# A change to a kernel

A Trainium2 kernel in raw Bass. Each change is traced through the code before it is run; then its result is given, and at the end why.

## The inputs

From the reference program:

~~~python
kernel_name = 'mk_cond_resid_d2_seqx_r4_fd4b69'
_drawn_inputs = setup_inputs
def setup_inputs(seed: int=0):
    np.random.seed(seed)
    _w = jnp.asarray
    def _rec_inputs():
        import jax
        import jax.numpy as jnp
        _rk = jax.random.key(seed)
        x = -0.000125 + 0.9999 * jax.random.normal(jax.random.fold_in(_rk, 1), (4, 512, 256), jnp.float32)
        _lenS = 512 - jax.random.randint(jax.random.fold_in(_rk, 7), (4,), 0, max(1, 512 // 4) + 1, jnp.int32)
        _lenS2 = 512 - jax.random.randint(jax.random.fold_in(_rk, 8), (4,), 0, max(1, 512 // 4) + 1, jnp.int32)
        cond_1024 = 0.00513981 + 1.0024 * jax.random.normal(jax.random.fold_in(_rk, 11), (4, 256), jnp.float32)
        return (x, cond_1024)
    x, cond_1024 = _rec_inputs()
    def _L0_cond_setup():
        import jax, jax.numpy as jnp
        import numpy as np
        IN_FEATURES = 256
        OUT_FEATURES = 256
        BATCH = 32
        SEQ = 256
        EPS = 1e-08
        key = jax.random.key(seed)
        k1, k2, k3 = jax.random.split(key, 3)
        Efou = jax.random.normal(k1, (BATCH, SEQ, IN_FEATURES), dtype=jnp.float32)
        y = jax.random.normal(k2, (BATCH, IN_FEATURES), dtype=jnp.float32)
        weight = jax.random.normal(k3, (IN_FEATURES, OUT_FEATURES), dtype=jnp.float32)
        return {'Efou': Efou, 'y': y, 'weight': weight}
    _L0_cond_all = _L0_cond_setup()
    _L0_cond_in = {k: v for k, v in _L0_cond_all.items() if k in ('weight',)}
    del _L0_cond_all
    def _L1_cond_setup():
        import jax, jax.numpy as jnp
        import numpy as np
        N, T, D, H = (128, 128, 256, 256)
        key = jax.random.key(seed)
        k1, k2, k3, k4 = jax.random.split(key, 4)
        x = jax.random.normal(k1, (N, T, D), dtype=jnp.float32)
        h0 = jax.random.normal(k2, (N, H), dtype=jnp.float32)
        Wx = jax.random.normal(k3, (D, H), dtype=jnp.float32) / np.sqrt(D)
        Wh = jax.random.normal(k4, (H, H), dtype=jnp.float32) / np.sqrt(H)
        b = jnp.zeros((H,), dtype=jnp.float32)
        return {'x': x, 'h0': h0, 'Wx': Wx, 'Wh': Wh, 'b': b}
    _L1_cond_all = _L1_cond_setup()
    _L1_cond_in = {k: v for k, v in _L1_cond_all.items() if k in ('Wx', 'Wh', 'b')}
    del _L1_cond_all
    return {'x': x, 'cond_1024': cond_1024, 'L0_cond_weight': _L0_cond_in['weight'], 'L1_cond_Wx': _L1_cond_in['Wx'], 'L1_cond_Wh': _L1_cond_in['Wh'], 'L1_cond_b': _L1_cond_in['b']}
def setup_inputs(seed=0):
    import zlib
    import numpy as np
    out = dict(_drawn_inputs(seed))
    spreads = {'L1_cond_b': (0.0, 0.1)}
    factors = {}
    for name, (base, spread) in spreads.items():
        noise = np.random.default_rng([zlib.crc32(name.encode()), seed]).standard_normal(out[name].shape)
        drawn = base * np.exp(spread * noise) if base else spread * noise
        out[name] = jnp.asarray(drawn.astype(out[name].dtype))
    for name, factor in factors.items():
        out[name] = (out[name] * factor).astype(out[name].dtype)
    return out
~~~

## The kernel

This version passes the check below.

~~~python
from contextlib import ExitStack
import concourse.bass as bass
from concourse import mybir
F32 = mybir.dt.float32
BF16 = mybir.dt.bfloat16
ALU = mybir.AluOpType
ACT = mybir.ActivationFunctionType
P = 128
Q = 32
QUADS = P // Q
BANK = 512
EPS = 1e-8
DMA = 16
L = 16
HL = L // 2
FILL = 512
WAIT_FILL = 64
X_TRANSPOSE = 0
LINEAR = (5, 6)
OUT_TRANSPOSE = (7, 8)
INPUT = (9, 10)
LATE = 2
LOAD_AT = 2
STORE_AT = 10
def build_cond_residual_rnn(nc, x, cond, w0, wx, wh, bias, out):
    B, T, D = x.shape
    HALVES = D // P
    BLOCKS = T // L
    N = B * L
    SLOTS = L // 2
    assert HALVES == 2 and D == HALVES * P and T == BLOCKS * L and BLOCKS >= 4 and N <= P
    EARLY = SLOTS - LATE // 2
    assert X_TRANSPOSE < LOAD_AT < LINEAR[0] and LINEAR[-1] < OUT_TRANSPOSE[0] and INPUT[-1] < L - 3
    assert OUT_TRANSPOSE[-1] <= HL < INPUT[0] and OUT_TRANSPOSE[-1] < STORE_AT
    ctx = ExitStack()
    with ctx:
        def sb(name, shape, dtype=F32):
            return ctx.enter_context(nc.sbuf_tensor(name, shape, dtype))
        def bank(name, count=1):
            return ctx.enter_context(nc.psum_tensor(name, [P, count * BANK], F32))
        def sem(name):
            return ctx.enter_context(nc.semaphore(name))
        w0_sb = sb("w0_sb", [P, HALVES, D])
        wx_sb = sb("wx_sb", [P, HALVES, D])
        wh_sb = sb("wh_sb", [P, HALVES, D])
        w0_sq = sb("w0_sq", [P, HALVES, D])
        bias_t = sb("bias_t", [P, HALVES])
        ident = sb("ident", [P, P])
        zeros = sb("zeros", [P, BANK], BF16)
        cond_rows = sb("cond_rows", [B, D])
        ys = sb("ys", [P, HALVES, B])
        ys_sq = sb("ys_sq", [P, HALVES, B])
        energy = sb("energy", [P, HALVES, B])
        minus_half = sb("minus_half", [P, HALVES, B])
        demod = sb("demod", [P, HALVES, B])
        tanh_probe = sb("tanh_probe", [1, 1])
        x_rows = sb("x_rows", [N, 2, D])
        out_rows = sb("out_rows", [N, D])
        x_t = sb("x_t", [P, HALVES, B, L])
        xs_t = sb("xs_t", [P, HALVES, B, L])
        lin_t = sb("lin_t", [P, HALVES, B, L])
        x2_next = sb("x2_next", [P, HALVES, B, L])
        x2_now = sb("x2_now", [P, HALVES, B, L])
        h_t = sb("h_t", [P, HALVES, L * B])
        sum_t = sb("sum_t", [P, HALVES, B, L])
        z_all = bank("z_all", 2 * HALVES)
        rows_ps = bank("rows_ps")
        lin_ps = bank("lin_ps")
        input_ps = bank("input_ps")
        idle_ps = bank("idle_ps")
        xt_ps, out_ps = rows_ps[:, 0:HALVES * N], rows_ps[0:N, HALVES * N:HALVES * N + D]
        cond_ps = lin_ps[:, 0:HALVES * B]
        energy_ps = input_ps[:, 0:HALVES * B]
        def z_columns(parity, half, lo, hi):
            at = (parity * HALVES + half) * BANK
            return z_all[:, at + lo:at + hi]
        cond_loaded = sem("cond_loaded")
        w0_loaded = sem("w0_loaded")
        wx_loaded = sem("wx_loaded")
        wh_loaded = sem("wh_loaded")
        bias_loaded = sem("bias_loaded")
        x_first_loaded = sem("x_first_loaded")
        zeros_set = sem("zeros_set")
        out_cleared = sem("out_cleared")
        ident_zeroed = sem("ident_zeroed")
        ident_ready = sem("ident_ready")
        minus_half_set = sem("minus_half_set")
        tanh_loaded = sem("tanh_loaded")
        cond_transposed = sem("cond_transposed")
        ys_ready = sem("ys_ready")
        ys_sq_ready = sem("ys_sq_ready")
        w0_sq_ready = sem("w0_sq_ready")
        energy_summed = sem("energy_summed")
        energy_ready = sem("energy_ready")
        demod_ready = sem("demod_ready")
        z_opened = sem("z_opened")
        lin_first_ready = sem("lin_first_ready")
        z_ready = [sem("z0_ready"), sem("z1_ready")]
        h_ready = [sem("h0_ready"), sem("h1_ready")]
        z_seeded = [sem("z_even_seeded"), sem("z_odd_seeded")]
        z_last_seeded = [sem("z_even_last_seeded"), sem("z_odd_last_seeded")]
        x_loaded = sem("x_loaded")
        xs_ready = sem("xs_ready")
        x_t_ready = sem("x_t_ready")
        x2_ready = sem("x2_ready")
        sum_ready = sem("sum_ready")
        x_transposed = sem("x_transposed")
        lin_summed = sem("lin_summed")
        lin_ready = sem("lin_ready")
        x2_kept = sem("x2_kept")
        input_summed = sem("input_summed")
        out_transposed = sem("out_transposed")
        out_rows_ready = sem("out_rows_ready")
        out_stored = sem("out_stored")
        def turns(engine, first, step):
            return nc.Fori(first, first + BLOCKS * step, step, engines=(engine.engine,))
        def token_rows(dram, t0):
            return dram[:, bass.ds(t0, L), :]
        def split_rows(w):
            return w.rearrange("(k p) n -> p k n", p=P)
        block_ctx = ctx.enter_context(nc.Block())
        @block_ctx.sync
        def _(sp):
            def load_rows(slot, t0, loaded):
                return sp.dma_start(x_rows[:, slot, :], token_rows(x, t0)).then_inc(loaded, DMA)
            sp.dma_start(cond_rows[:], cond).then_inc(cond_loaded, DMA)
            load_rows(1, 0, x_first_loaded)
            sp.dma_start(bias_t[:], bias.rearrange("(h p) -> p h", p=P), allow_slow_non_contiguous=True).then_inc(bias_loaded, DMA)
            load_rows(0, L, x_loaded)
            def load(i):
                sp.wait_ge(x_transposed, i + 2)
                sp.wait_ge(z_ready[0], i * L + LOAD_AT + 1)
                load_rows(0, min(i + 2, BLOCKS - 1) * L, x_loaded)
            def store(i):
                sp.wait_ge(out_rows_ready, i + 2)
                if i < BLOCKS - 1:
                    sp.wait_ge(z_ready[0], (i + 1) * L + STORE_AT + 1)
                sp.dma_start(token_rows(out, i * L), out_rows[:]).then_inc(out_stored, DMA)
            load(0)
            for i in range(1, BLOCKS - 1):
                load(i)
                store(i - 1)
            store(BLOCKS - 2)
            store(BLOCKS - 1)
            sp.wait_ge(out_stored, DMA * (BLOCKS + 2))
        @block_ctx.gpsimd
        def _(pool):
            nc.gpsimd.memset(ident[:], 0.0).then_inc(ident_zeroed, 1)
            nc.gpsimd.memset(minus_half[:], -0.5).then_inc(minus_half_set, 1)
            pool.wait_ge(ident_zeroed, 1)
            nc.gpsimd.affine_select(out=ident[:], in_=ident[:], compare_op=ALU.not_equal, fill=1.0,
                                    base=0, pattern=[[-1, P]], channel_multiplier=1).then_inc(ident_ready, 1)
            nc.gpsimd.memset(h_t[:, :, HL * B:(L - 1) * B], 0.0).then_inc(out_cleared, 1)
            nc.gpsimd.memset(x2_now[:, :, :, HL:L], 0.0).then_inc(out_cleared, 1)
            nc.gpsimd.memset(sum_t[:, :, :, 0:HL], 0.0).then_inc(out_cleared, 1)
            nc.gpsimd.memset(out_rows[0:1, 0:1], 0.0).then_inc(out_stored, 2 * DMA)
            pool.wait_ge(minus_half_set, 1)
            pool.wait_ge(energy_ready, 1)
            nc.gpsimd.tensor_tensor(demod[:], energy[:], minus_half[:], ALU.pow).then_inc(demod_ready, 1)
        @block_ctx.tensor
        def _(pe):
            def stream_zeros(columns):
                while columns > 0:
                    n = min(columns, BANK)
                    nc.tensor.matmul(idle_ps[0:Q, 0:n], zeros[:, 0:Q], zeros[:, 0:n], start=True, stop=True,
                                     tile_position=(0, 0))
                    columns -= n
            def transpose_x(slot):
                for half in range(HALVES):
                    last = nc.tensor.transpose(xt_ps[:, half * N:(half + 1) * N],
                                               x_rows[:, slot, half * P:(half + 1) * P], ident[0:N, 0:N])
                last.then_inc(x_transposed, 1)
            def transpose_out(half):
                return nc.tensor.transpose(out_ps[:, half * P:(half + 1) * P],
                                           sum_t[:, half].rearrange("p b t -> p (b t)"), ident[:])
            def by_tiles(dst, weights, half, moving, **flags):
                for q in range(QUADS):
                    at = half * P + Q * q
                    last = nc.tensor.matmul(dst[Q * q:Q * (q + 1), :], weights[:, at:at + Q], moving,
                                            tile_position=(0, Q * q), **flags)
                return last
            def piece_of_product(dst, weights, tokens, half, k, **flags):
                flags = flags or dict(start=(k == 0), stop=(k == HALVES - 1))
                return by_tiles(dst[:, half * N:(half + 1) * N], weights[:, k], half,
                                tokens[:, k].rearrange("p b t -> p (b t)"), **flags)
            PIECES = [(half, k) for half in range(HALVES) for k in range(HALVES)]
            pe.wait_ge(zeros_set, 1)
            for half in range(HALVES):
                for parity in range(2):
                    last = by_tiles(z_columns(parity, half, 0, SLOTS * B), zeros, 0, zeros[:, 0:SLOTS * B],
                                    start=True, stop=True)
            last.then_inc(z_opened, 1)
            stream_zeros(1024)
            pe.wait_ge(ident_ready, 1)
            pe.wait_ge(cond_loaded, DMA)
            for k in range(HALVES):
                last = nc.tensor.transpose(cond_ps[:, k * B:(k + 1) * B], cond_rows[:, k * P:(k + 1) * P],
                                           ident[0:B, 0:B])
            last.then_inc(cond_transposed, 1)
            stream_zeros(512)
            pe.wait_ge(ys_sq_ready, 1)
            pe.wait_ge(w0_sq_ready, HALVES)
            for half in range(HALVES):
                for k in range(HALVES):
                    last = by_tiles(energy_ps[:, half * B:(half + 1) * B], w0_sq[:, k], half, ys_sq[:, k],
                                    start=(k == 0), stop=(k == HALVES - 1))
            last.then_inc(energy_summed, 1)
            pe.wait_ge(x_first_loaded, DMA)
            transpose_x(1)
            pe.wait_ge(w0_loaded, DMA)
            pe.wait_ge(xs_ready, L)
            for half, k in PIECES:
                last = piece_of_product(lin_ps, w0_sb, xs_t, half, k)
            last.then_inc(lin_summed, 1)
            pe.wait_ge(wx_loaded, DMA)
            pe.wait_ge(x_t_ready, L)
            pe.wait_ge(energy_ready, 1)
            by_tiles(input_ps[:, 0:HALVES * N], zeros, 0, zeros[:, 0:HALVES * N], start=True, stop=True)
            for half, k in PIECES:
                piece_of_product(input_ps, wx_sb, x_t, half, k, start=False, stop=True, skip_group_check=True)
            stream_zeros(256)
            for k in range(HALVES):
                pe.wait_ge(lin_first_ready, k + 1)
                for half in range(HALVES):
                    last = piece_of_product(input_ps, wx_sb, lin_t, half, k, start=False, stop=True,
                                            skip_group_check=True)
            last.then_inc(input_summed, 1)
            stream_zeros(256)
            pe.wait_ge(wh_loaded, DMA)
            pe.wait_ge(out_cleared, 3)
            ORDERS = ([(0, 0), (0, 1), (1, 0), (1, 1)], [(0, 0), (1, 0), (0, 1), (1, 1)])
            h_due = pe.alloc_register("h_due")
            step_last = pe.alloc_register("step_last")
            due = pe.alloc_register("due")
            pe.reg_mov(h_due, 1)
            def recurrence(s):
                before = B * ((s - 1) % L)
                at = B * (s // 2)
                waited = set()
                for k, half in ORDERS[s % 2]:
                    if k not in waited:
                        pe.wait_ge(h_ready[k], step_last if s == L - 1 else h_due)
                        waited.add(k)
                    last = by_tiles(z_columns(s % 2, half, at, at + B), wh_sb[:, k], half,
                                    h_t[:, k, before:before + B], start=False, stop=True, skip_group_check=True)
                    if k == HALVES - 1:
                        last.then_inc(z_ready[half], 1)
                if s == L - 2:
                    pe.reg_add(step_last, h_due, 1)
                    pe.reg_add(h_due, h_due, 2)
                elif s < L - 2:
                    pe.reg_add(h_due, h_due, 1)
            for parity in range(2):
                pe.wait_ge(z_seeded[parity], 1)
            nc.br("pe_turn", engines=(pe.engine,))
            with nc.body("pe_turn", valid_engines=(pe.engine,)):
                for s in range(L):
                    recurrence(s)
                    if s == X_TRANSPOSE:
                        pe.reg_add(due, h_due, DMA - 2)
                        pe.wait_ge(x_loaded, due)
                        stream_zeros(WAIT_FILL)
                        transpose_x(0)
                    elif s in (1, 2):
                        stream_zeros(FILL)
                        pe.wait_ge(z_last_seeded[(s - 1) % 2], h_due)
                        stream_zeros(WAIT_FILL)
                    elif s in LINEAR:
                        half = LINEAR.index(s)
                        if half == 0:
                            pe.reg_add(due, h_due, L)
                            pe.wait_ge(xs_ready, due)
                            pe.wait_ge(x_t_ready, due)
                        for k in range(HALVES):
                            last = piece_of_product(lin_ps, w0_sb, xs_t, half, k)
                        if half == HALVES - 1:
                            last.then_inc(lin_summed, 1)
                    elif s in INPUT:
                        half = INPUT.index(s)
                        if half == 0:
                            pe.reg_add(due, h_due, L)
                            pe.wait_ge(x2_ready, due)
                        for k in range(HALVES):
                            last = piece_of_product(input_ps, wx_sb, x2_next, half, k)
                        if half == HALVES - 1:
                            last.then_inc(input_summed, 1)
                    elif s in OUT_TRANSPOSE:
                        half = OUT_TRANSPOSE.index(s)
                        if half == 0:
                            pe.reg_add(due, h_due, HL - 9)
                            pe.wait_ge(sum_ready, due)
                            stream_zeros(WAIT_FILL)
                        last = transpose_out(half)
                        if half == HALVES - 1:
                            last.then_inc(out_transposed, 1)
                    elif s == L - 3:
                        stream_zeros(FILL)
                        pe.wait_ge(z_seeded[0], h_due)
                        stream_zeros(WAIT_FILL)
                    elif s == L - 2:
                        stream_zeros(FILL)
                        pe.wait_ge(z_seeded[1], step_last)
                        stream_zeros(WAIT_FILL)
                    else:
                        stream_zeros(FILL)
                pe.br_lt(h_due, BLOCKS * L + 1, on_true="pe_turn", on_false="pe_turns_end")
            nc.switch_bb("pe_turns_end")
            pe.wait_ge(sum_ready, HL * (2 * BLOCKS + 1))
            for half in range(HALVES):
                last = transpose_out(half)
            last.then_inc(out_transposed, 1)
        @block_ctx.vector
        def _(dve):
            def cut(tile, lo, hi):
                return tile[:].rearrange("p h b t -> p (h b) t")[:, :, lo:hi]
            def rows(psum):
                return psum.rearrange("p (c t) -> p c t", t=L)
            def per_column(tile):
                return tile[:].rearrange("p h (b o) -> p (h b) o", o=1).broadcast_to([P, HALVES * B, L])
            def take_x(n):
                dve.wait_ge(x_transposed, n)
                nc.vector.tensor_tensor(cut(xs_t, 0, L), rows(xt_ps), per_column(ys), ALU.mult).then_inc(xs_ready, L)
                nc.vector.tensor_copy(x_t[:].rearrange("p h b t -> p (h b t)"), xt_ps).then_inc(x_t_ready, L)
            def make_x2(n):
                dve.wait_ge(lin_summed, n)
                nc.vector.tensor_tensor(cut(lin_t, 0, L), rows(lin_ps[:, 0:HALVES * N]), per_column(demod), ALU.mult)\
                    .then_inc(lin_ready, 1)
                dve.wait_ge(lin_ready, n - 1)
                dve.wait_ge(x_t_ready, n * L)
                nc.vector.tensor_tensor(x2_next[:], lin_t[:], x_t[:], ALU.add).then_inc(x2_ready, L)
            def keep_x2(lo, hi):
                nc.vector.tensor_copy(cut(x2_now, lo, hi), cut(x2_next, lo, hi)).then_inc(x2_kept, 1)
            def add_out(lo, hi):
                for half in range(HALVES):
                    h = h_t[:, half, B * lo:B * hi].rearrange("p (t b) -> p b t", b=B)
                    last = nc.vector.tensor_tensor(sum_t[:, half, :, lo:hi], x2_now[:, half, :, lo:hi], h, ALU.add)
                last.then_inc(sum_ready, HL)
            def seed(parity, lo, hi):
                src = input_ps[:, 0:HALVES * N].rearrange("p (h b u v) -> p v h u b", h=HALVES, b=B, v=2)
                banks = z_all[:, parity * HALVES * BANK:(parity + 1) * HALVES * BANK]
                dst = banks.rearrange("p (h c) -> p h c", h=HALVES)[:, :, 0:SLOTS * B]\
                    .rearrange("p h (u b) -> p h u b", b=B)
                every = bias_t[:].rearrange("p (h u b) -> p h u b", u=1, b=1)\
                    .broadcast_to([P, HALVES, hi - lo, B])
                return nc.vector.tensor_tensor(dst[:, :, lo:hi], src[:, parity, :, lo:hi], every, ALU.add)
            def copy_out(n):
                dve.wait_ge(out_transposed, n)
                nc.vector.tensor_copy(out_rows[:], out_ps).then_inc(out_rows_ready, 1)
            def states_written(count):
                for ready in h_ready:
                    dve.wait_ge(ready, count)
            nc.vector.memset(zeros[:], 0.0).then_inc(zeros_set, 1)
            dve.wait_ge(cond_transposed, 1)
            nc.vector.tensor_scalar(ys[:].rearrange("p h b -> p (h b)"), cond_ps, float(D) ** -0.5,
                                    None, ALU.mult).then_inc(ys_ready, 1)
            dve.wait_ge(ys_ready, 1)
            nc.vector.tensor_tensor(ys_sq[:], ys[:], ys[:], ALU.mult).then_inc(ys_sq_ready, 1)
            for half in range(HALVES):
                nc.vector.tensor_copy(h_t[:, half, B * (L - 1):B * L],
                                      cond_ps[:, half * B:(half + 1) * B]).then_inc(h_ready[half], 1)
            dve.wait_ge(w0_loaded, DMA)
            nc.vector.tensor_tensor(w0_sq[:, 0], w0_sb[:, 0], w0_sb[:, 0], ALU.mult).then_inc(w0_sq_ready, 1)
            dve.wait_ge(energy_summed, 1)
            nc.vector.tensor_scalar(energy[:].rearrange("p h b -> p (h b)"), energy_ps, EPS, None,
                                    ALU.add).then_inc(energy_ready, 1)
            take_x(1)
            dve.wait_ge(lin_summed, 1)
            dve.wait_ge(demod_ready, 1)
            for half in range(HALVES):
                factor = demod[:, half].rearrange("p (b o) -> p b o", o=1).broadcast_to([P, B, L])
                nc.vector.tensor_tensor(lin_t[:, half], rows(lin_ps[:, half * N:(half + 1) * N]), factor, ALU.mult)\
                    .then_inc(lin_first_ready, 1)
            dve.wait_ge(z_opened, 1)
            dve.wait_ge(bias_loaded, DMA)
            dve.wait_ge(input_summed, 1)
            for parity in range(2):
                seed(parity, 0, EARLY).then_inc(z_seeded[parity], 1)
            dve.wait_ge(lin_first_ready, HALVES)
            dve.wait_ge(x_t_ready, L)
            nc.vector.tensor_tensor(x2_next[:], lin_t[:], x_t[:], ALU.add).then_inc(x2_ready, L)
            dve.wait_ge(x2_ready, L)
            dve.wait_ge(out_cleared, 3)
            keep_x2(0, HL)
            with turns(dve, 0, 1) as i:
                for parity in range(2):
                    states_written(i * L + parity + 2)
                    seed(parity, EARLY, SLOTS).then_inc(z_last_seeded[parity], L)
                dve.wait_ge(x2_kept, 2 * i + 1)
                add_out(HL, L)
                dve.wait_ge(sum_ready, HL * (2 * i + 1))
                keep_x2(HL, L)
                take_x(i + 2)
                dve.wait_ge(x2_kept, 2 * i + 2)
                make_x2(i + 2)
                dve.wait_ge(out_stored, DMA * (i + 1))
                copy_out(i + 1)
                states_written(i * L + HL + 1)
                add_out(0, HL)
                dve.wait_ge(x2_ready, L * (i + 2))
                dve.wait_ge(sum_ready, HL * (2 * i + 2))
                keep_x2(0, HL)
                dve.wait_ge(input_summed, i + 2)
                for parity in range(2):
                    states_written(i * L + L - 2 + parity)
                    seed(parity, 0, EARLY).then_inc(z_seeded[parity], L)
            states_written(BLOCKS * L + 1)
            add_out(HL, L)
            dve.wait_ge(out_stored, DMA * (BLOCKS + 1))
            copy_out(BLOCKS + 1)
        @block_ctx.scalar
        def _(act):
            act.dma_start(w0_sb[:], split_rows(w0)).then_inc(w0_loaded, DMA)
            act.wait_ge(minus_half_set, 1)
            nc.scalar.activation(tanh_probe[:], minus_half[0:1, 0, 0:1], ACT.Tanh).then_inc(tanh_loaded, 1)
            act.dma_start(wx_sb[:], split_rows(wx)).then_inc(wx_loaded, DMA)
            act.wait_ge(w0_loaded, DMA)
            nc.scalar.activation(w0_sq[:, 1], w0_sb[:, 1], ACT.Square).then_inc(w0_sq_ready, 1)
            act.dma_start(wh_sb[:], split_rows(wh)).then_inc(wh_loaded, DMA)
            with turns(act, 0, 1) as i:
                for s in range(L):
                    at = B * (s // 2)
                    for half in range(HALVES):
                        act.wait_ge(z_ready[half], i * L + s + 1)
                        nc.scalar.activation(h_t[:, half, B * s:B * (s + 1)], z_columns(s % 2, half, at, at + B),
                                             ACT.Tanh).then_inc(h_ready[half], 1)
_INS = ["x", "cond_1024", "L0_cond_weight", "L1_cond_Wx", "L1_cond_Wh", "L1_cond_b"]
_OUTS = [((4, 512, 256), "float32")]
def kernel(**inputs):
    import numpy as _np
    import concourse.bacc as _bacc
    from concourse import mybir as _mybir
    from concourse.bass_utils import run_bass_kernel_spmd as _run
    nc = _bacc.Bacc("TRN2", target_bir_lowering=False, num_devices=1)
    arrays, args = {}, []
    for name in _INS:
        a = _np.ascontiguousarray(inputs[name])
        arrays[f"in_{name}_dram"] = a
        args.append(nc.dram_tensor(f"in_{name}_dram", a.shape, _mybir.dt.from_np(a.dtype), kind="ExternalInput").ap())
    for i, (shape, dtype) in enumerate(_OUTS):
        dt = _mybir.dt.from_np(_np.dtype(dtype))
        args.append(nc.dram_tensor(f"out_{i}_dram", shape, dt, kind="ExternalOutput").ap())
    build_cond_residual_rnn(nc, *args)
    r = _run(nc, [arrays], core_ids=[0])
    return r.results[0]["out_0_dram"]
~~~

## The check

Each version is built for the chip and then run in the instruction-level simulator with its race detector on. The run must end, and the outputs must be finite and agree with the reference within bounds. A version can fail by a data race, a semaphore race, a deadlock, NaN or inf, wrong values, a read of memory that it has not written, or a refusal by the build. The simulator fills memory that was never written with NaN and refuses most reads of bytes that still belong to an earlier tile.

## Change 1, to the kernel above

~~~diff
--- before.py
+++ after.py
@@ -69,6 +69,7 @@
         input_ps = bank("input_ps")
         idle_ps = bank("idle_ps")
         xt_ps, out_ps = rows_ps[:, 0:HALVES * N], rows_ps[0:N, HALVES * N:HALVES * N + D]
+        last_ps = idle_ps[0:N, 0:P]
         cond_ps = lin_ps[:, 0:HALVES * B]
         energy_ps = input_ps[:, 0:HALVES * B]
         def z_columns(parity, half, lo, hi):
@@ -112,10 +113,16 @@
         out_transposed = sem("out_transposed")
         out_rows_ready = sem("out_rows_ready")
         out_stored = sem("out_stored")
+        last_sum_ready = [sem("sum0_last_ready"), sem("sum1_last_ready")]
+        last_transposed = [sem("out0_last_transposed"), sem("out1_last_transposed")]
+        last_copied = [sem("rows0_last_copied"), sem("rows1_last_copied")]
+        last_stored = sem("last_stored")
         def turns(engine, first, step):
             return nc.Fori(first, first + BLOCKS * step, step, engines=(engine.engine,))
         def token_rows(dram, t0):
             return dram[:, bass.ds(t0, L), :]
+        def last_rows(half):
+            return out[:, bass.ds(T - L, L), half * P:(half + 1) * P]
         def split_rows(w):
             return w.rearrange("(k p) n -> p k n", p=P)
         block_ctx = ctx.enter_context(nc.Block())
@@ -133,16 +140,17 @@
                 load_rows(0, min(i + 2, BLOCKS - 1) * L, x_loaded)
             def store(i):
                 sp.wait_ge(out_rows_ready, i + 2)
-                if i < BLOCKS - 1:
-                    sp.wait_ge(z_ready[0], (i + 1) * L + STORE_AT + 1)
+                sp.wait_ge(z_ready[0], (i + 1) * L + STORE_AT + 1)
                 sp.dma_start(token_rows(out, i * L), out_rows[:]).then_inc(out_stored, DMA)
             load(0)
             for i in range(1, BLOCKS - 1):
                 load(i)
                 store(i - 1)
             store(BLOCKS - 2)
-            store(BLOCKS - 1)
-            sp.wait_ge(out_stored, DMA * (BLOCKS + 2))
+            sp.wait_ge(last_copied[0], 1)
+            sp.dma_start(last_rows(0), out_rows[:, 0:P]).then_inc(last_stored, DMA)
+            sp.wait_ge(out_stored, DMA * (BLOCKS + 1))
+            sp.wait_ge(last_stored, HALVES * DMA)
         @block_ctx.gpsimd
         def _(pool):
             nc.gpsimd.memset(ident[:], 0.0).then_inc(ident_zeroed, 1)
@@ -305,10 +313,11 @@
                         stream_zeros(FILL)
                 pe.br_lt(h_due, BLOCKS * L + 1, on_true="pe_turn", on_false="pe_turns_end")
             nc.switch_bb("pe_turns_end")
-            pe.wait_ge(sum_ready, HL * (2 * BLOCKS + 1))
-            for half in range(HALVES):
-                last = transpose_out(half)
-            last.then_inc(out_transposed, 1)
+            for half in range(HALVES):
+                pe.wait_ge(last_sum_ready[half], 1)
+                rows_out = out_ps[:, 0:P] if half == 0 else last_ps
+                nc.tensor.transpose(rows_out, sum_t[:, half].rearrange("p b t -> p (b t)"),
+                                    ident[:]).then_inc(last_transposed[half], 1)
         @block_ctx.vector
         def _(dve):
             def cut(tile, lo, hi):
@@ -330,10 +339,12 @@
                 nc.vector.tensor_tensor(x2_next[:], lin_t[:], x_t[:], ALU.add).then_inc(x2_ready, L)
             def keep_x2(lo, hi):
                 nc.vector.tensor_copy(cut(x2_now, lo, hi), cut(x2_next, lo, hi)).then_inc(x2_kept, 1)
+            def add_half(half, lo, hi):
+                h = h_t[:, half, B * lo:B * hi].rearrange("p (t b) -> p b t", b=B)
+                return nc.vector.tensor_tensor(sum_t[:, half, :, lo:hi], x2_now[:, half, :, lo:hi], h, ALU.add)
             def add_out(lo, hi):
                 for half in range(HALVES):
-                    h = h_t[:, half, B * lo:B * hi].rearrange("p (t b) -> p b t", b=B)
-                    last = nc.vector.tensor_tensor(sum_t[:, half, :, lo:hi], x2_now[:, half, :, lo:hi], h, ALU.add)
+                    last = add_half(half, lo, hi)
                 last.then_inc(sum_ready, HL)
             def seed(parity, lo, hi):
                 src = input_ps[:, 0:HALVES * N].rearrange("p (h b u v) -> p v h u b", h=HALVES, b=B, v=2)
@@ -404,9 +415,11 @@
                     states_written(i * L + L - 2 + parity)
                     seed(parity, 0, EARLY).then_inc(z_seeded[parity], L)
             states_written(BLOCKS * L + 1)
-            add_out(HL, L)
+            for half in range(HALVES):
+                add_half(half, HL, L).then_inc(last_sum_ready[half], 1)
             dve.wait_ge(out_stored, DMA * (BLOCKS + 1))
-            copy_out(BLOCKS + 1)
+            dve.wait_ge(last_transposed[0], 1)
+            nc.vector.tensor_copy(out_rows[:, 0:P], out_ps[:, 0:P]).then_inc(last_copied[0], 1)
         @block_ctx.scalar
         def _(act):
             act.dma_start(w0_sb[:], split_rows(w0)).then_inc(w0_loaded, DMA)
@@ -423,6 +436,11 @@
                         act.wait_ge(z_ready[half], i * L + s + 1)
                         nc.scalar.activation(h_t[:, half, B * s:B * (s + 1)], z_columns(s % 2, half, at, at + B),
                                              ACT.Tanh).then_inc(h_ready[half], 1)
+            act.wait_ge(out_stored, DMA * (BLOCKS + 1))
+            act.wait_ge(last_transposed[1], 1)
+            nc.scalar.copy(out_rows[:, P:D], last_ps).then_inc(last_copied[1], 1)
+            act.wait_ge(last_copied[1], 1)
+            act.dma_start(last_rows(1), out_rows[:, P:D]).then_inc(last_stored, DMA)
 _INS = ["x", "cond_1024", "L0_cond_weight", "L1_cond_Wx", "L1_cond_Wh", "L1_cond_b"]
 _OUTS = [((4, 512, 256), "float32")]
 def kernel(**inputs):
~~~

### Trace

1. The hunks in order, with B=4, L=16, N=64, BLOCKS=32, P=128, D=256.
 - `last_ps = idle_ps[0:N, 0:P]`: a view of the idle bank, partitions 0-63, columns 0-127.
 - Seven new semaphores: `last_sum_ready`, `last_transposed` and `last_copied` (two each), and `last_stored`. `last_rows(half)` is a DRAM view of shape [4,16,128].
 - SP: `store` loses its `if`; the last store becomes a half-0 store; the final waits change.
 - PE tail: two transposes, each with its own wait and increment. Half 1 goes to `last_ps`.
 - DVE: `add_half` is split out of `add_out`. The tail adds per half and copies only half 0.
 - ACT tail: waits, a copy of half 1, and a DMA of half 1.

2. Does the unconditional wait in `store` ever ask for too much? The calls are `store(0)` to `store(30)`. The largest wait is `z_ready[0]` at 31*16+10+1 = 507. PE raises that semaphore once per step, up to 512. The old `if` was true for all these calls, so nothing changes.

3. Are the `out_stored` counts right? Pool starts it at 32. 31 stores of 16 add 496, giving 528 = 16*33 = `DMA * (BLOCKS + 1)`. SP, DVE and ACT all wait for 528, the full total, so every store has landed.
 During the turns, `copy_out(i + 1)` waits for 16(i+1). At turn 0 the wait is 16 of 32, at turn 2 it is 48 (store 0 landed), and at turn 31 it is 512 (store 29 landed). Store 30 waits for `out_rows_ready` 32, raised by `copy_out(32)` in turn 31. There is one store in flight at a time, so no partial DMA count is mistaken for another's.

4. What did PE's old wait on `sum_ready` protect? It waited for 8*65 = 520, covering the final `add_out` and everything earlier on DVE. Now `sum_ready` ends at 8*64 = 512.
 Its remaining consumers: PE at s=7 in turn i has `h_due` 16i+9 and asks for 16i+8, which is 504 at turn 31. DVE's largest wait is 8*64 = 512. Both are reached.

5. Could the PE tail read an unfinished `sum_t`? Half 0 waits for `last_sum_ready[0]`, attached to the half-0 add of columns 8-15. Columns 0-7 were written by `add_out(0, HL)` in turn 31. DVE itself then waited `sum_ready` to 8*64 before `keep_x2(0, HL)`, so that write completed before the later add was issued. Half 1 is the same through `last_sum_ready[1]`. While PE reads half 0, DVE writes half 1: different bytes of `sum_t`. That read is ordered.

6. Could the half-0 transpose overwrite `out_ps` before `copy_out(32)` has read it? `copy_out(32)` raises `out_rows_ready` to 32, but PE does not wait on that. It does wait on `last_sum_ready[0]`, from an instruction far later on DVE. The PSUM page of the Trainium skill states that VectorE's queue is strict FIFO; waits on states from later steps also separate the copy from the add. `take_x(33)`, the other reader of that bank, is earlier still. Between the half-0 add and DVE's wait on `last_transposed[0]`, DVE touches only SBUF. Closed by the DVE order before `last_sum_ready[0]`.

7. Is there a bank conflict between the two tails? The Trainium skill's PSUM page says that two engines in one bank and quadrant at once collide. The half-1 transpose writes the idle bank, while DVE may be reading `out_ps[:, 0:P]` in the rows bank: different banks. ACT reads the idle bank after `last_transposed[1]`, and PE issues nothing afterwards. Had half 1 stayed in `out_ps`, it would have met DVE's copy; `last_ps` is in another bank.

8. Is `last_ps` clean? `stream_zeros` wrote partitions 0-31 of it, all on PE and earlier; PE's matmuls complete in program order. The transpose is fp32, with `sum_t[:, 1]` of [128,64] giving [64,128], and it covers all of `last_ps`. Those tail transposes are single writes, not accumulating groups. ACT's 64 by 128 read is therefore all data.

9. In the tail, `out_rows` is now written by two engines. DVE writes columns 0-127 and ACT columns 128-255: disjoint bytes. Against earlier use, both wait for `out_stored` 528. Store 30 had itself waited on `copy_out(32)`, so neither its write nor its read can overlap the new ones. SP's half-0 DMA waits `last_copied[0]`; ACT's half-1 DMA waits its own `last_copied[1]`, which is needed because issue order alone would not make the copy complete.

10. Are the new operands legal? `nc.scalar.copy` reads fp32 PSUM and writes fp32 SBUF, both allowed for ScalarE. Both new DMAs are on HWDGE engines, SBUF to DRAM, same dtype. The shape pairing [4,16,128] with [64,128] has the same form as the existing [4,16,256] with [64,256]; here each run is 128*4 = 512 contiguous bytes, so the last dimension remains contiguous. The DRAM rows are t = 496..511, inside T. Column ranges 0-127 and 128-255 are disjoint, so the two DMAs interleave without sharing bytes.

11. Can `last_stored` be met wrongly? It gets 16 from SP's queue and 16 from ACT's. The only wait is 32, which needs both complete increments. The per-half semaphores each have a single increment and wait for 1.

12. Is there a wait cycle? PE's tail needs DVE's adds, which need ACT's final states (513 per half). DVE's copy needs store 30 and transpose 0. ACT's tail needs store 30 and transpose 1. SP issues store 30 after `z_ready[0]` 507 and then waits on DVE's copy. No step needs a later tail step. The unused `out_transposed` 33 and `out_rows_ready` 33 have no remaining waits: `copy_out(32)` asks for 32 and `store(30)` for 32.

13. The riskiest access is ACT writing `out_rows[:, P:D]` beside SP's and DVE's use; `act.wait_ge(out_stored, DMA * (BLOCKS + 1))` closes it. The next is half 1 in the idle bank, closed by `last_transposed[1]`. A small remainder is how the detector treats interleaved DRAM columns and a total from two DMA queues. No fault was found, so a pass is forecast.

Verdict before the run: it passes the check (chance of passing: 88 in 100).

### Result

The version passed the check. It also gave the right result on a Trainium2 chip.

## Why change 1 passed

A near version failed with a data race:

~~~text
PsumBankConflict: PSUM bank conflict (core 0): DVE READ(rows_ps) and the earlier PE WRITE(rows_ps) both use PSUM bank 4, partitions 0-31, and nothing orders them: the earlier instruction is PE instruction #9919 and engine DVE is only synchronized with PE instructions through #9918.
Prior Instruction I-747 :  PE Matmult wait:S[sum1_last_ready]>=1 out=[dt.float32@rows_ps_set+256:[[512, 64], [1, 128]]] in=[dt.float32@ident_set:[[128, 128], [1, 128]], dt.float32@sum_t_set+64:[[128, 128], [1, 64]]] start_tensor_calc=True stop_tensor_calc=True is_transpose=True tile_size=(128, 64) tile_position=(0, 0)  update:S[out1_last_transposed]++1
[cut]
~~~

From that version to this one:

~~~diff
--- before.py
+++ after.py
@@ -70,4 +70,5 @@
         idle_ps = bank("idle_ps")
         xt_ps, out_ps = rows_ps[:, 0:HALVES * N], rows_ps[0:N, HALVES * N:HALVES * N + D]
+        last_ps = idle_ps[0:N, 0:P]
         cond_ps = lin_ps[:, 0:HALVES * B]
         energy_ps = input_ps[:, 0:HALVES * B]
@@ -315,5 +316,7 @@
             for half in range(HALVES):
                 pe.wait_ge(last_sum_ready[half], 1)
-                transpose_out(half).then_inc(last_transposed[half], 1)
+                rows_out = out_ps[:, 0:P] if half == 0 else last_ps
+                nc.tensor.transpose(rows_out, sum_t[:, half].rearrange("p b t -> p (b t)"),
+                                    ident[:]).then_inc(last_transposed[half], 1)
         @block_ctx.vector
         def _(dve):
@@ -436,5 +439,5 @@
             act.wait_ge(out_stored, DMA * (BLOCKS + 1))
             act.wait_ge(last_transposed[1], 1)
-            nc.scalar.copy(out_rows[:, P:D], out_ps[:, P:D]).then_inc(last_copied[1], 1)
+            nc.scalar.copy(out_rows[:, P:D], last_ps).then_inc(last_copied[1], 1)
             act.wait_ge(last_copied[1], 1)
             act.dma_start(last_rows(1), out_rows[:, P:D]).then_inc(last_stored, DMA)
~~~

The place most easily broken is the PSUM bank of the half-1 transpose in the tail. Each half now has its own wait, so after `last_transposed[0]` DVE copies `out_ps[:, 0:P]` while PE may still be transposing half 1. Here that transpose writes `last_ps = idle_ps[0:N, 0:P]`, in another bank, and ACT reads it there after `act.wait_ge(last_transposed[1], 1)`.

The near version sent both halves to `out_ps` through `transpose_out(half)`. Its message names the PE write to `rows_ps_set+256`, updating `out1_last_transposed`, against a DVE read of `rows_ps`; DVE was synchronized only through the PE instruction before it. Offset 256 is `HALVES * N + P`, the half-1 columns. The DVE read is likely the half-0 copy, whose columns are 128 to 255 of the bank: disjoint columns, same bank, partitions 0-31 named. The PSUM page of the Trainium skill gives the rule: two engines in one bank and quadrant at once collide, whatever the address. Before the change, one increment after both transposes and `dve.wait_ge(out_transposed, n)` in `copy_out` kept DVE out until both were done.

ACT's read of `out_ps[:, P:D]` in the near version would also have shared the bank with DVE's copy; the printed message does not show that pair.

The trace in hindsight. The forecast was right. Step 7 decided it, saying "Had half 1 stayed in `out_ps`, it would have met DVE's copy", which is the near version's message.

Step 8's "PE's matmuls complete in program order" is as the Trainium skill states. The recounted values 507, 528, 520, 512 and 504 hold.

Step 6 is loose: "waits on states from later steps also separate the copy from the add" is not itself completion of the copy; the strict FIFO it cites carries the order.

The pass settles step 13's doubts about interleaved DRAM columns and a total of 32 from two DMA queues. No step rested on left-out lines.

To carry over. When one completion signal over several PSUM writes is split so that a reader starts after the first, check whether the later writes share the reader's bank and quadrant, even at disjoint columns.
